# A change to a kernel

A Trainium2 kernel in raw Bass. Each change is traced through the code before it is run; then its result is given, and at the end why.

## The inputs

From the reference program:

~~~python
kernel_name = 'mk_adj_ffn_d1_adj_256_29fe9d'
_drawn_inputs = setup_inputs
def setup_inputs(seed: int = 0):
    np.random.seed(seed)
    _w = jnp.asarray
    def _rec_inputs():
        import jax
        import jax.numpy as jnp
        _gk = jax.random.key(seed)
        x = -0.0005207 + 1.001 * jax.random.normal(jax.random.fold_in(_gk, 1), (8192, 256), jnp.float32)
        _a = jax.random.bernoulli(jax.random.fold_in(_gk, 2), 0.000488281, (8192, 8192))
        adj = _a.astype(jnp.int32)
        return x, adj
    x, adj = _rec_inputs()
    def _L0_gnn_setup():
        import jax, jax.numpy as jnp
        import numpy as np
        ALPHA = 0.2
        MASK_VAL = -9000000000000000.0
        key = jax.random.key(seed)
        k1, k2, k3, k4 = jax.random.split(key, 4)
        N, Fin, Fout = (8192, 256, 256)
        h = jax.random.normal(k1, (N, Fin), dtype=jnp.float32)
        adj = jax.random.randint(k2, (N, N), 0, 2, dtype=jnp.int32)
        W = jax.random.normal(k3, (Fin, Fout), dtype=jnp.float32) * 0.06
        a = jax.random.normal(k4, (2 * Fout, 1), dtype=jnp.float32) * 0.06
        return {'h': h, 'adj': adj, 'W': W, 'a': a}
    _L0_gnn_all = _L0_gnn_setup()
    _L0_gnn_in = {k: v for k, v in _L0_gnn_all.items() if k in ('W', 'a', )}
    del _L0_gnn_all
    def _L0_ffn_setup():
        import jax, jax.numpy as jnp
        import numpy as np
        B, K, D = (512, 16, 256)
        E = 32
        H = int(D * 0.25)
        key = jax.random.key(seed)
        ks = jax.random.split(key, 7)
        d_rs = D ** (-0.5)
        h_rs = H ** (-0.5)
        x = jax.random.normal(ks[0], (B, K, D), dtype=jnp.float32)
        router_w = jax.random.uniform(ks[1], (E, D), jnp.float32, -d_rs, d_rs)
        router_b = jax.random.uniform(ks[2], (E,), jnp.float32, -d_rs, d_rs)
        W1 = jax.random.uniform(ks[3], (E, D, H), jnp.float32, -h_rs, h_rs)
        b1 = jax.random.uniform(ks[4], (E, H), jnp.float32, -h_rs, h_rs)
        W2 = jax.random.uniform(ks[5], (E, H, D), jnp.float32, -d_rs, d_rs)
        b2 = jax.random.uniform(ks[6], (E, D), jnp.float32, -d_rs, d_rs)
        return {'x': x, 'router_w': router_w, 'router_b': router_b, 'W1': W1, 'b1': b1, 'W2': W2, 'b2': b2}
    _L0_ffn_all = _L0_ffn_setup()
    _L0_ffn_in = {k: v for k, v in _L0_ffn_all.items() if k in ('router_w', 'router_b', 'W1', 'b1', 'W2', 'b2', )}
    del _L0_ffn_all
    return {
        "x": x,
        "adj": adj,
        "L0_gnn_W": _L0_gnn_in["W"],
        "L0_gnn_a": _L0_gnn_in["a"],
        "L0_ffn_router_w": _L0_ffn_in["router_w"],
        "L0_ffn_router_b": _L0_ffn_in["router_b"],
        "L0_ffn_W1": _L0_ffn_in["W1"],
        "L0_ffn_b1": _L0_ffn_in["b1"],
        "L0_ffn_W2": _L0_ffn_in["W2"],
        "L0_ffn_b2": _L0_ffn_in["b2"],
    }
def setup_inputs(seed=0):
    import zlib
    import numpy as np
    out = dict(_drawn_inputs(seed))
    spreads = {}
    factors = {'L0_ffn_b1': 6.415}
    for name, (base, spread) in spreads.items():
        noise = np.random.default_rng([zlib.crc32(name.encode()), seed]).standard_normal(out[name].shape)
        drawn = base * np.exp(spread * noise) if base else spread * noise
        out[name] = jnp.asarray(drawn.astype(out[name].dtype))
    for name, factor in factors.items():
        out[name] = (out[name] * factor).astype(out[name].dtype)
    return out
~~~

## The kernel

This version passes the check below. Parts that the changes do not touch are left out, as marked.

~~~python
import concourse.bass as bass
from concourse import mybir
from collections import namedtuple
from contextlib import ExitStack
P = 128
D = 256
DH = D // P
E = 32
H = 64
ROW = 260
Q = 4
TOP = 8
K = 16
# ... lines 14 to 20 stand in the diff
ALPHA = 0.2
MASK_VAL = -9000000000000000.0
NO_TOKEN = 1.0e6
Does = namedtuple("Does", "ahead search decode attend fetch prepare load post place")
def gat_moe(nc, x, adj, gW, ga, rw, rb, W1, b1, W2, b2, out, table, region):
    f32, i32, u32 = mybir.dt.float32, mybir.dt.int32, mybir.dt.uint32
    bf16, f8 = mybir.dt.bfloat16, mybir.dt.float8e4
    ALU, ACT, AX = mybir.AluOpType, mybir.ActivationFunctionType, mybir.AxisListType
    N = x.shape[0]
    NS = N // P
    LAG = NS // GROUP
    C = N // Q
    WORDS = C // FOLD
    CAND = K * FOLD
    UNIT = 4096
    NONE_WORD = 2.75 - 2 ** FOLD
# ... lines 37 to 43 stand in the diff
            return ctx.enter_context(nc.sbuf_tensor(name, shape, dt))
        def ps(name, shape, dt=f32):
            return ctx.enter_context(nc.psum_tensor(name, shape, dt))
        def sem(name):
            return ctx.enter_context(nc.semaphore(name))
        ident = sb("ident", [P, P])
        ones_f = sb("ones_f", [P, P])
        ones_b = sb("ones_b", [P, P], bf16)
        before = sb("before", [P, P], bf16)
# ... lines 53 to 55 left out
        fields = sb("fields", [P, K, FOLD + 1], i32)
        code_base = sb("code_base", [P, K, FOLD])
        expert_no = sb("expert_no", [P, E])
# ... lines 59 to 65 stand in the diff
        tail_no = sb("tail_no", [P, KT])
        upto = sb("upto", [P, P], bf16)
        minus_half = sb("minus_half", [P, GROUP])
        part_no = sb("part_no", [P, 1])
        pad_row = sb("pad_row", [P, ROW])
        w_aug = sb("w_aug", [P, DH, D + 2])
        w_raw = sb("w_raw", [P, DH, D])
        w_t = sb("w_t", [P, DH, D])
        a_sb = sb("a_sb", [P, DH, 2])
# ... lines 75 to 84 stand in the diff
        ve = sb("ve", [P, GROUP])
        rs = sb("rs", [P, GROUP])
# ... lines 87 to 105 left out
        keys = sb("keys", [P, NS, K])
        tails = sb("tails", [P, NS], bf16)
# ... lines 108 to 118 left out
        most_tail = sb("most_tail", [1, 1])
        most_words = sb("most_words", [P, Q])
        idx = [sb(f"idx{i}", [P, GATHERS], u32) for i in range(2)]
        G_all = sb("G_all", [P, 2 * GROUP, ROW])
# ... lines 123 to 126 left out
        mx = sb("mx", [P, 1])
        nmx = sb("nmx", [P, 1])
# ... lines 129 to 145 left out
        lidx = sb("lidx", [P, TOP], u32)
        ef = sb("ef", [P, 1])
        oh = sb("oh", [P, E], bf16)
        count = sb("count", [P, E])
        c2 = sb("c2", [P, E])
        c3 = sb("c3", [P, E])
        posf = sb("posf", [P, 1])
# ... lines 153 to 183 stand in the diff
        psT = ps("psT", [P, 512])
        psL = ps("psL", [P, 512])
        psC = psL
        psXn = [psT, psO[0]]
        psX = [psF[0], psW[0]]
        psH = [psL, psW[1]]
        const_in = sem("const_in")
        ffn_in = sem("ffn_in")
        consts = sem("consts")
# ... lines 193 to 198 left out
        pl_rs = sem("pl_rs")
        v_xn = sem("v_xn")
# ... lines 201 to 214 left out
        a_tail = sem("a_tail")
# ... lines 216 to 219 left out
        v_slot = sem("v_slot")
# ... lines 221 to 231 left out
        v_post = sem("v_post")
        v_place = sem("v_place")
# ... lines 234 to 241 left out
        v_flag = sem("v_flag")
        pe_flag = sem("pe_flag")
# ... lines 244 to 246 left out
        d_pe = sem("d_pe")
        d_a = sem("d_a")
# ... lines 249 to 266 stand in the diff
        VS = 5
        VT = 4
        def groups(eng, step):
            def pair(i):
                for par in range(2):
                    step(i * 2 + par, par, i, i * 2 + par > 0, i * 2 + par + 1 < LAG)
            pair(0)
            if LAG > 4:
# ... lines 275 to 282 left out
        def rounds(eng, step):
            def peeled(u0, u1):
                for u in range(u0, u1):
                    step(u, u % 2, does(u))
            def loop(u0, u1):
                if u1 > u0:
                    with eng.Fori(u0 // 2, u1 // 2) as i:
                        for par in range(2):
                            step(i * 2 + par, par, does(u0))
            peeled(0, 4)
            loop(4, NS - LAG - 2)
            peeled(max(4, NS - LAG - 2), NS - LAG + 2)
            loop(NS - LAG + 2, NS - 2)
            peeled(NS - 2, NS + 2)
        def dense_strips(eng, step):
            with eng.Fori(0, NS // 2) as i:
                for par in range(2):
# ... lines 300 to 310 stand in the diff
                    if not isinstance(i, int) or 0 <= i - lag < BLOCKS:
                        stage(i - lag, (r - lag) % RING, turn if lag <= r else turn - 1)
            eng.wait_ge(v_plan, PLAN_STEPS)
            eng.nop(nofuse=True)
            steps = eng.value_load(steps_i[0:1, 0:1], min_val=1, max_val=BLOCKS + TAIL)
            for r in range(RING):
                step(r, r, 0)
            with eng.Fori(1, TURNS) as turn:
                with eng.If(steps > turn * RING):
                    for r in range(RING):
                        step(turn * RING + r, r, turn)
            with eng.If(steps > TURNS * RING):
                for i in range(TURNS * RING, BLOCKS + TAIL):
# ... lines 324 to 336 stand in the diff
            def load_group(g, par, i):
                sp.wait_ge(v_xn, g * GROUP + GROUP)
                sp.nop(nofuse=True)
                sp.dma_start(xg[par][:, :, :],
                             x[bass.ds(g * GROUP * P, GROUP * P), :].rearrange("(r p) d -> p r d", p=P)
                             ).then_inc(xg_in[par], 16)
            def load_strip(t):
                for q in range(Q):
                    sp.wait_ge(a_sg, t * Q + q + 1)
                    sp.nop(nofuse=True)
                    sp.dma_start(raw[q], adj[bass.ds(t * P, P), q * C:(q + 1) * C]).then_inc(raw_in[q], 16)
            def load_x(v, par):
                sp.wait_ge(v_post, v * VP + 3)
                sp.nop(nofuse=True)
                sp.dma_start(xr[par][:, :], x[bass.ds(v * P, P), :]).then_inc(xr_in[par], 16)
            def group(g, par, i, behind, ahead):
                load_group(g, par, i)
# ... lines 354 to 384 stand in the diff
            flag = sp.value_load(flag_i[0:1, 0:1], min_val=0, max_val=4 * P)
            with sp.If(flag > 0):
                def dense(t, par):
                    with sp.Fori(0, NS) as b:
                        sp.wait_ge(d_v, t * DV_STRIP + b * DV_A + 1)
                        sp.nop(nofuse=True)
                        sp.dma_start(adj_block[:, :], adj[bass.ds(t * P, P), bass.ds(b * P, P)]).then_inc(d_in, 16)
                        sp.wait_ge(d_in, (t * NS + b) * 16 + 16)
                        sp.nop(nofuse=True)
                    with sp.Fori(0, NS) as b:
                        sp.wait_ge(d_v, t * DV_STRIP + NS * DV_A + 2 + b * 2 + 1)
                        sp.nop(nofuse=True)
                        sp.dma_start(G[0][:, 0, :], table[bass.ds(b * P, P), :]).then_inc(d_wh, 16)
                        sp.wait_ge(d_wh, (t * NS + b) * 16 + 16)
                        sp.nop(nofuse=True)
                    sp.wait_ge(v_post, (t + NS) * VP + 3)
                    sp.nop(nofuse=True)
                    sp.dma_start(xr[par][:, :], x[bass.ds(t * P, P), :]).then_inc(xr_in[par], 16)
                dense_strips(sp, dense)
                sp.wait_ge(sc_out[0], 16 * NS)
# ... lines 405 to 416 stand in the diff
            sp.wait_ge(sc_out[0], 8 * NS)
            sp.nop(nofuse=True)
            sp.wait_ge(sc_out[1], 8 * NS)
            sp.nop(nofuse=True)
            def load_block(b, r, turn):
                row = sp.value_load(plan_i[0:1, bass.ds(b, 1)], min_val=0, max_val=NULL_ROW)
                sp.wait_ge(v_y, b + 1)
                sp.nop(nofuse=True)
                sp.dma_start(xb[r][:, :], region[bass.ds(row, P), :]).then_inc(xb_in[r], 16)
            blocks_loop(sp, [(load_block, 0)])
        @block.gpsimd
        def _(pool):
# ... lines 429 to 440 left out
            pool.iota(slot_no[:, :], [[1, P]], base=0, channel_multiplier=0,
                      allow_small_or_imprecise_dtypes=True).then_inc(consts, 1)
            pool.iota(row_code[:, :], [[1, P]], base=1, channel_multiplier=0,
                      allow_small_or_imprecise_dtypes=True).then_inc(consts, 1)
            pool.iota(tail_no[:, :], [[1, KT]], base=0, channel_multiplier=0,
                      allow_small_or_imprecise_dtypes=True).then_inc(consts, 1)
            for par in range(2):
                pool.iota(tail_row[par][:, KT + 2:KT + 3], [[0, 1]], base=1, channel_multiplier=1,
                          allow_small_or_imprecise_dtypes=True).then_inc(consts, 1)
            pool.iota(code_base[:, :, :], [[0, K], [-WORDS, FOLD]], base=N, channel_multiplier=0,
# ... lines 451 to 458 stand in the diff
            pool.iota(token_no[:, :], [[P, NS]], base=0, channel_multiplier=1,
                      allow_small_or_imprecise_dtypes=True).then_inc(consts, 1)
            pool.iota(part_no[:, :], [[0, 1]], base=0, channel_multiplier=1,
                      allow_small_or_imprecise_dtypes=True).then_inc(consts, 1)
            pool.wait_ge(v_const, 11)
            pool.nop(nofuse=True)
            for par in range(2):
                pool.dma_start(table[N:N + 1, par * (ROW // 2):(par + 1) * (ROW // 2)],
                               pad_row[0:1, 0:ROW // 2]).then_inc(tab_out[par], 16)
            def inverse_stds(g):
                pool.wait_ge(v_var, g + 1)
                pool.nop(nofuse=True)
# ... lines 471 to 476 stand in the diff
            def group(g, par, i, behind, ahead):
                if ahead:
                    inverse_stds(g + 1)
                pool.wait_ge(v_wh, g * GROUP + GROUP + 2)
                pool.nop(nofuse=True)
                pool.dma_start(table[bass.ds(g * GROUP * P, GROUP * P), :].rearrange("(r p) d -> p r d", p=P),
# ... lines 483 to 495 left out
            def gather(par, k0, k1, done):
                for k in range(k0, k1):
                    pool.indirect_dma_start(
                        out=G[par][:, k, :], out_offset=None, in_=table[:, :],
                        in_offset=bass.IndirectOffsetOnAxis(ap=idx[par][:, k:k + 1], axis=0),
                        bounds_check=mean_row if k == 0 else last_row, oob_is_err=False).then_inc(done[par], 16)
# ... lines 502 to 534 left out
            pool.wait_ge(v_flag, 6)
            pool.nop(nofuse=True)
            flag = pool.value_load(flag_i[0:1, 0:1], min_val=0, max_val=4 * P)
            with pool.If(flag > 0):
                def dense(t, par):
# ... lines 540 to 563 stand in the diff
            with nc.allow_non_contiguous_dma(reason="two small vectors"):
                act.dma_start(a_sb[:, :, 0:1], ga[D:2 * D, :].rearrange("(h p) o -> p h o", p=P)).then_inc(const_in, 16)
# ... lines 566 to 638 left out
            with act.If(flag > 0):
                def dense(t, par):
                    with act.Fori(0, NS) as b:
                        act.wait_ge(d_v, t * DV_STRIP + NS * DV_A + 2 + b * 2 + 1)
                        act.activation(diag[:, 1, :], scores[:, bass.ds(b * P, P)], ACT.Exp, bias=nmx[:, 0:1],
                                       accum_out=dsum[:, bass.ds(b, 1)]).then_inc(d_a, 1)
                    act.wait_ge(d_v, (t + 1) * DV_STRIP + 1)
                    act.wait_ge(v_post, (t + NS) * VP + 2 * VP)
                    act.activation(hh[:, :], dacc[:, :], ACT.Copy, scale=rden[0][:, 0:1]).then_inc(a_h, 1)
# ... lines 648 to 654 stand in the diff
                               ACT.Copy).then_inc(a_xb, 1)
            def copy_w1(b, r, turn):
# ... lines 657 to 670 stand in the diff
        def _(v):
            v.sem_inc(v_wh, 2)
            v.sem_inc(v_xn, 2 * GROUP)
            v.sem_inc(v_top, Q)
            v.sem_inc(v_post, 2 * VP)
            v.sem_inc(v_place, VE)
            v.sem_inc(v_y, RING)
# ... lines 678 to 681 left out
            half = WORDS // 2
            for q in range(Q):
                v.memset(word_no[P // 2:P, q, :], q * C / UNIT)
            v.memset(most_words[:, :], NONE_WORD).then_inc(v_const, 1)
# ... lines 686 to 699 stand in the diff
            for k in range(2):
                v.tensor_scalar(word_no[0:P // 2, :, k * half:(k + 1) * half],
                                slot_no[0:P // 2, 0:half].unsqueeze(1).to_broadcast([P // 2, Q, half]),
                                float(k * half), 1.0 / UNIT, ALU.add, ALU.mult).then_inc(v_fold_w, 1)
# ... lines 704 to 732 left out
            def decode_words(t):
                at = t * VD
# ... lines 735 to 737 left out
            def decode_bits(t):
                at = t * VD
# ... lines 740 to 742 left out
            def decode_columns(t):
                at = t * VD
# ... lines 745 to 797 left out
            def prepare(g, par, i, behind, ahead):
# ... lines 799 to 827 left out
                table_rows(g, par, i, GROUP - 2)
                table_rows(g, par, i, GROUP - 1)
                search(g, 0)
                search(g, 1)
                v.wait_ge(v_wh, g * GROUP + GROUP + 2)
                v.tensor_copy(s2[:, bass.ds(g * GROUP, GROUP)], table_rows_sb[par][:, :, D])
                v.tensor_copy(s1[:, bass.ds(g * GROUP, GROUP)], table_rows_sb[par][:, :, D + 1]).then_inc(v_s, 1)
# ... lines 835 to 841 stand in the diff
            v.wait_ge(a_xT, 2 * NS + 4)
            v.tensor_reduce(xmean[:, :], xsum[:, :, :], AX.X, ALU.add).then_inc(v_w, 1)
            v.wait_ge(v_w, 3 * DH + 2)
            v.tensor_scalar(xmean[:, :], xmean[:, :], 1.0 / N, None, ALU.mult).then_inc(v_w, 1)
            v.wait_ge(pe_w, DH + 3)
            v.tensor_copy(mean_sb[:, 0:D + 1], psW[0][0:1, 0:D + 1]).then_inc(v_wh, 1)
            v.wait_ge(v_s, LAG)
# ... lines 849 to 862 left out
            def rows_of_slots(u, par):
                at = u * VT
# ... lines 865 to 883 left out
            def softmax(u, par):
                at = u * VS
# ... lines 886 to 971 left out
            def post_all(w, par, i16, strip):
# ... lines 973 to 983 left out
                place_one_hot(w)
# ... lines 985 to 990 stand in the diff
                return (w - par) * 8
            def step(u, par, do):
                t, w, y = u + LAG, u - 1, u - 2
# ... lines 994 to 996 left out
                if do.attend:
                    slot_scores(u, par, half_up(u, par) * GATHERS)
# ... lines 999 to 1051 left out
                    post_norm(w, 1 - par)
                if do.place:
# ... lines 1054 to 1070 stand in the diff
                v.wait_ge(v_place, NS * VE + VE)
                v.tensor_copy(count[:, :], region_base[:, :])
                v.engine_nop().then_inc(d_v, 1)
                def dense(t, par):
                    A = t * DV_STRIP + 1
                    with v.Fori(0, NS) as b:
                        at = A + b * DV_A
                        v.tensor_scalar(diag[:, 0, :], ident[:, :], s2[:, bass.ds(b, 1)], None, ALU.mult).then_inc(d_v, 1)
                        v.wait_ge(d_in, (t * NS + b) * 16 + 16)
                        v.tensor_scalar(diag[:, 2, :], adj_block[:, :], 0.0, None, ALU.is_gt).then_inc(d_v, 1)
# ... lines 1081 to 1092 left out
                    at = A + NS * DV_A
# ... lines 1094 to 1102 left out
                    v.wait_ge(d_v, at + 2 + 2 * NS)
                    v.tensor_reduce(den[:, :], dsum[:, :], AX.X, ALU.add)
# ... lines 1105 to 1109 left out
            def planned(ins):
                nonlocal n
# ... lines 1112 to 1133 stand in the diff
                                               op0=ALU.mult, op1=ALU.add, accum_out=plan[:, col:col + 1])))
            pick(1, le, nbf)
            v.wait_ge(v_plan, planned(v.tensor_scalar(plan[:, 2:3], plan[:, 1:2], part_no[:, 0:1], -float(P), ALU.subtract, ALU.mult)))
# ... lines 1137 to 1156 stand in the diff
            assert n == PLAN_STEPS
            def block_norm(b, r, turn):
                v.wait_ge(xb_in[r], turn * 16 + 16)
                if not isinstance(b, int) or b >= 2:
                    v.wait_ge(pe_xb, b - 1)
                v.tensor_scalar(xnb[r % 2][:, :], xb[r][:, 0:D], xb[r][:, D:D + 1], xb[r][:, D + 1:D + 2],
# ... lines 1163 to 1178 stand in the diff
            pe.sem_inc(pe_wh, 2)
            pe.sem_inc(pe_o, 2)
            pe.sem_inc(pe_lg, 1)
# ... lines 1182 to 1188 stand in the diff
                    pe.wait_ge(v_w, fh)
                    pe.nop(nofuse=True)
                for kh in range(DH):
                    mm = pe.transpose(psT[:, kh * P:(kh + 1) * P], w_raw[:, kh, fh * P:(fh + 1) * P], ident[:, :])
                mm.then_inc(pe_w, 1)
            pe.wait_ge(v_w, DH)
            pe.nop(nofuse=True)
            for kh in range(DH):
                for fh in range(DH):
                    mm = pe.matmul(psL[:, 2 * kh:2 * kh + 2], w_t[:, fh, kh * P:(kh + 1) * P], a_sb[:, fh, :],
                                   start=(fh == 0), stop=(fh == DH - 1))
            mm.then_inc(pe_w, 1)
            for h in range(DH):
                mm = pe.transpose(psW[0][:, h * E:(h + 1) * E], rw_sb[:, h * P:(h + 1) * P], ident[0:E, 0:E])
            mm.then_inc(pe_w, 1)
            pe.wait_ge(v_w, 3 * DH)
            def transposes(s, r):
# ... lines 1206 to 1208 left out
                for h in range(DH):
                    mm = pe.transpose(psXn[r % 2][:, h * P:(h + 1) * P], xn[r % 2][:, h * P:(h + 1) * P], ident[:, :])
                mm.then_inc(pe_xT, 1)
            def table_rows(s, r):
# ... lines 1213 to 1215 left out
                for h in range(DH):
                    mm = pe.matmul(psW[r % 2][:, 0:D + 2], xT[r % 2][:, h, :], w_aug[:, h, :],
# ... lines 1218 to 1242 left out
            for h in range(DH):
                mm = pe.matmul(psW[0][0:1, 0:D + 2], xmean[:, h:h + 1], w_aug[:, h, :],
# ... lines 1245 to 1278 left out
            def post_transposes(w):
# ... lines 1280 to 1282 left out
                for h in range(DH):
                    mm = pe.transpose(psT[:, h * P:(h + 1) * P], xn2[:, h * P:(h + 1) * P], ident[:, :])
                mm.then_inc(pe_t2, 1)
            def logits(w):
# ... lines 1287 to 1289 left out
                for h in range(DH):
                    mm = pe.matmul(psL[:, 0:E], xT2[:, h, :], rw_t[:, h, :], start=(h == 0), stop=(h == DH - 1))
                mm.then_inc(pe_lg, 1)
            def ranks(w):
# ... lines 1294 to 1299 stand in the diff
                tail_slots(u, u)
            def step(u, par, do):
                if do.attend:
                    tail_scores(u, par)
                if do.search:
                    fold(u + LAG, par, 0)
# ... lines 1306 to 1312 left out
                if do.search:
                    fold(u + LAG, par, 1)
                if do.prepare:
                    tail_slots(u + 2, par)
                if do.place:
# ... lines 1318 to 1328 stand in the diff
                def dense(t, par):
                    with pe.Fori(0, NS) as b:
                        pe.wait_ge(d_v, t * DV_STRIP + 1 + b * DV_A + 1)
                        pe.matmul(psC[:, 0:P], ones_f[:, :], diag[:, 0, :], start=True, stop=True).then_inc(d_pe, 1)
                    with pe.Fori(0, NS) as b:
# ... lines 1334 to 1344 left out
            for j, col in ((0, 6), (1, 0)):
                mm = pe.matmul(psC[0:1, j * P:(j + 1) * P], plan[:, col:col + 1], ident[:, :], start=True, stop=True)
            mm.then_inc(pe_plan, 1)
            def block_transposes(b, r, turn):
                pe.wait_ge(v_xb, b + 1)
                for h in range(DH):
                    mm = pe.transpose(psX[r % 2][:, h * P:(h + 1) * P], xnb[r % 2][:, h * P:(h + 1) * P], ident[:, :])
                mm.then_inc(pe_xb, 1)
# ... lines 1353 to 1368 stand in the diff
def kernel(**inputs):
    import numpy as np
# ... lines 1371 to 1384 left out
~~~

## The check

Each version is built for the chip and then run in the instruction-level simulator with its race detector on. The run must end, and the outputs must be finite and agree with the reference within bounds. A version can fail by a data race, a semaphore race, a deadlock, NaN or inf, wrong values, a read of memory that it has not written, or a refusal by the build. The simulator fills memory that was never written with NaN and refuses most reads of bytes that still belong to an earlier tile.

## Change 1, to the kernel above

~~~diff
--- before.py
+++ after.py
@@ -14,7 +14,9 @@
 KD = 5
 KT = K - KD
 GATHERS = KD + 1
-RING = 6
+RING = 12
+STORES = 3
+TAIL = 3
 FOLD = 8
 GROUP = 8
 EPS = 1e-5
@@ -37,7 +39,7 @@
     SPAN = N + 2 * P
     BLOCKS = NS + E - 1
     NULL_ROW = E // 2 * SPAN
-    assert RING % 2 == 0 and 2 * GROUP >= GROUP + GATHERS and BLOCKS // RING <= E and LAG % 2 == 0 and NS % (2 * GROUP) == 0 and NS >= LAG + 4 and 3 * RING <= BLOCKS <= P
+    assert RING % STORES == 0 and RING % 2 == 0 and TAIL % STORES == 0 and 2 * GROUP >= GROUP + GATHERS and BLOCKS // RING <= E and LAG % 2 == 0 and NS % (2 * GROUP) == 0 and NS >= LAG + 4 and 3 * RING <= BLOCKS <= P
     ctx = ExitStack()
     with ctx:
         def sb(name, shape, dt=f32):
@@ -59,7 +61,8 @@
         region_base = sb("region_base", [P, E])
         direction = sb("direction", [P, E])
         first_block = sb("first_block", [P, E])
-        pad_shift = sb("pad_shift", [P, E])
+        tokens = sb("tokens", [P, E])
+        lead = sb("lead", [P, E])
         token_no = sb("token_no", [P, NS])
         slot_no = sb("slot_no", [P, P])
         row_code = sb("row_code", [P, P])
@@ -75,10 +78,9 @@
         rw_sb = sb("rw_sb", [E, D])
         rw_t = sb("rw_t", [P, DH, E])
         rb_sb = sb("rb_sb", [P, E])
-        w1_sb = sb("w1_sb", [P, E, DH, H])
-        b1_t = sb("b1_t", [H, E])
-        w2_sb = sb("w2_sb", [H + 1, E, D])
-        w1_flat = w1_sb[:, :, :, :].rearrange("p e h n -> p (e h n)")
+        w1_sb = sb("w1_sb", [P, E, DH * H + 1])
+        w2_sb = sb("w2_sb", [P, E, D])
+        w1_flat = w1_sb[:, :, :].rearrange("p e n -> p (e n)")
         xg = [w1_flat[:, i * GROUP * D:(i + 1) * GROUP * D].rearrange("p (r d) -> p r d", r=GROUP) for i in range(2)]
         st = sb("st", [P, GROUP, 6])
         mv = sb("mv", [P, GROUP, 2])
@@ -153,31 +155,28 @@
         posu = [sb(f"posu{i}", [P, 1], u32) for i in range(2)]
         nbi = sb("nbi", [P, E], i32)
         nbj = sb("nbj", [P, E], i32)
-        nbf = sb("nbf", [P, E])
-        cum = [sb(f"cum{i}", [P, E]) for i in range(2)]
+        cum = [sb(f"cum{i}", [P, E // 2 + E]) for i in range(3)]
         le = sb("le", [P, E])
         le2 = sb("le2", [P, E])
         plan = sb("plan", [P, 8])
         plan_i = sb("plan_i", [1, 2 * P], i32)
-        pad_i = sb("pad_i", [1, E], i32)
         steps_f = sb("steps_f", [1, 2])
         turn_of = sb("turn_of", [1, E])
-        steps_i = sb("steps_i", [1, 4], i32)
+        steps_i = sb("steps_i", [1, 2], i32)
         scores = raw_all[:, :].bitcast(f32)
         adj_block = sb("adj_block", [P, P], i32)
         dsum = sb("dsum", [P, NS])
         dacc = sb("dacc", [P, D])
+        flagm = sb("flagm", [P, 2])
         flagc = sb("flagc", [P, 2])
         flag_i = sb("flag_i", [1, 2], i32)
         xb = [sb(f"xb{i}", [P, ROW]) for i in range(RING)]
         xnb = [sb(f"xnb{i}", [P, D]) for i in range(2)]
         xTb = [sb(f"xTb{i}", [P, DH, P]) for i in range(2)]
-        w1_b = [sb(f"w1_b{i}", [P, DH, P]) for i in range(2)]
-        b1_b = [sb(f"b1_b{i}", [H, 1]) for i in range(2)]
-        w2_b = [sb(f"w2_b{i}", [P, D]) for i in range(2)]
+        w1_b = [sb(f"w1_b{i}", [P, H + P]) for i in range(2)]
         hT = [sb(f"hT{i}", [P, P]) for i in range(2)]
-        yb = [sb(f"yb{i}", [P, D]) for i in range(2)]
-        tok = [sb(f"tok{i}", [P, 1], u32) for i in range(2)]
+        yb = [sb(f"yb{i}", [P, D]) for i in range(STORES)]
+        tok = [sb(f"tok{i}", [P, 1], u32) for i in range(STORES)]
         psF = [ps(f"psF{i}", [P, 512]) for i in range(2)]
         psW = [ps(f"psW{i}", [P, 512]) for i in range(2)]
         psO = [ps(f"psO{i}", [P, 512]) for i in range(2)]
@@ -249,18 +248,17 @@
         v_plan = sem("v_plan")
         pe_plan = sem("pe_plan")
         pad_out = sem("pad_out")
-        pad_out_pool = sem("pad_out_pool")
         xb_in = [sem(f"xb_in{i}") for i in range(RING)]
         v_xb = sem("v_xb")
         pe_xb = sem("pe_xb")
         a_xb = sem("a_xb")
-        v_w2 = sem("v_w2")
+        w2_zero = sem("w2_zero")
         a_w1 = sem("a_w1")
         pe_h = sem("pe_h")
         a_hT = sem("a_hT")
         pe_y = sem("pe_y")
         v_y = sem("v_y")
-        y_out = [sem(f"y_out{i}") for i in range(2)]
+        y_out = [sem(f"y_out{i}") for i in range(STORES)]
         VP = 8
         VE = 9
         VD = 12
@@ -300,11 +298,9 @@
                     step(i * 2 + par, par)
         DV_A = 7
         DV_STRIP = NS * DV_A + 2 + NS * 2 + 1
-        PLAN_PADS = 2
-        PLAN_ROWS = PLAN_PADS + 27
-        PLAN_STEPS = PLAN_ROWS + 8
+        PLAN_ROWS = 24
+        PLAN_STEPS = PLAN_ROWS + 7
         TURNS = BLOCKS // RING
-        TAIL = 3
         def blocks_loop(eng, stages):
             def step(i, r, turn):
                 for stage, lag in stages:
@@ -324,13 +320,6 @@
                     step(i, i % RING, i // RING)
             return steps
         block = ctx.enter_context(nc.Block())
-        def pad_experts(eng, first, end, done):
-            eng.wait_ge(v_plan, PLAN_PADS)
-            eng.nop(nofuse=True)
-            with eng.Fori(first // 2, end // 2) as pair:
-                rows = [eng.value_load(pad_i[0:1, bass.ds(pair * 2 + k, 1)], min_val=0, max_val=NULL_ROW) for k in range(2)]
-                for row in rows:
-                    eng.dma_start(region[bass.ds(row, P), :], pad_row[:, :]).then_inc(done, 16)
         @block.sync
         def _(sp):
             sp.dma_start(w_raw[:, :, :], gW.rearrange("(h p) n -> p h n", p=P)).then_inc(const_in, 16)
@@ -354,31 +343,33 @@
                 load_strip(g)
             groups(sp, group)
             load_strip(LAG)
-            def load_weights(u):
-                sp.wait_ge(v_post, (u - 1) * VP + 3)
-                sp.nop(nofuse=True)
-                half = E // 2
-                if u < NS:
-                    e = (u - NS + 2) * half
-                    sp.dma_start(w2_sb[0:H, e:e + half, :], W2[e:e + half].rearrange("e k n -> k e n")).then_inc(ffn_in, 16)
-                if u == NS - 1:
+            def load_weights(part):
+                if part == 0:
+                    sp.wait_ge(v_xn, NS + 2 * GROUP)
+                    sp.nop(nofuse=True)
+                    sp.wait_ge(w2_zero, 1)
+                    sp.nop(nofuse=True)
                     sp.dma_start(w2_sb[H:H + 1, :, :], b2.rearrange("(o e) n -> o e n", o=1)).then_inc(ffn_in, 16)
                     with nc.allow_non_contiguous_dma(reason="a small matrix, transposed"):
-                        sp.dma_start(b1_t[:, :], b1.rearrange("e n -> n e")).then_inc(ffn_in, 16)
-                sp.wait_ge(v_xn, NS + 2 * GROUP)
-                sp.nop(nofuse=True)
-                quarter = E // 4
-                for part in {NS - 1: (0,), NS: (1,), NS + 1: (2, 3)}.get(u, ()):
-                    e = part * quarter
-                    sp.dma_start(w1_sb[:, e:e + quarter, :, :].rearrange("p e h n -> p (e h) n"),
-                                 W1[e:e + quarter].rearrange("e (h p) n -> p (e h) n", p=P)).then_inc(ffn_in, 16)
+                        sp.dma_start(w1_sb[0:H, :, DH * H], b1.rearrange("e n -> n e")).then_inc(ffn_in, 16)
+                quarter = E // LAG
+                e = part * quarter
+                sp.dma_start(w2_sb[0:H, e:e + quarter, :], W2[e:e + quarter].rearrange("e k n -> k e n")).then_inc(ffn_in, 16)
+                for h in range(DH):
+                    sp.dma_start(w1_sb[:, e:e + quarter, h * H:(h + 1) * H],
+                                 W1[e:e + quarter, h * P:(h + 1) * P, :].rearrange("e p n -> p e n")).then_inc(ffn_in, 16)
+            def load_pads(part):
+                for e in range(part * E // LAG, (part + 1) * E // LAG):
+                    at = e // 2 * SPAN + e % 2 * (SPAN - P)
+                    sp.dma_start(region[at:at + P, :], pad_row[:, :]).then_inc(pad_out, 16)
             def step(u, par, do):
                 if do.ahead:
                     load_strip(u + LAG + 1)
                 if do.load:
                     load_x(u, par)
-                if isinstance(u, int) and u >= NS - 2:
-                    load_weights(u)
+                if isinstance(u, int) and NS - LAG <= u < NS:
+                    load_weights(u - NS + LAG)
+                    load_pads(u - NS + LAG)
             rounds(sp, step)
             sp.wait_ge(v_flag, 6)
             sp.nop(nofuse=True)
@@ -405,12 +396,9 @@
                 sp.nop(nofuse=True)
                 sp.wait_ge(sc_out[1], 16 * NS)
                 sp.nop(nofuse=True)
-            pad_experts(sp, 0, 10, pad_out)
             sp.wait_ge(v_plan, PLAN_STEPS)
             sp.nop(nofuse=True)
-            sp.wait_ge(pad_out, 16 * 20)
-            sp.nop(nofuse=True)
-            sp.wait_ge(pad_out_pool, 16 * (E - 20))
+            sp.wait_ge(pad_out, 16 * E)
             sp.nop(nofuse=True)
             sp.wait_ge(null_out, 16)
             sp.nop(nofuse=True)
@@ -451,8 +439,8 @@
                       allow_small_or_imprecise_dtypes=True).then_inc(consts, 1)
             pool.iota(expert_no[:, :], [[1, E]], base=0, channel_multiplier=0,
                       allow_small_or_imprecise_dtypes=True).then_inc(consts, 1)
-            for tile, at, step_odd in ((region_base, 0, SPAN - 1), (direction, 1, -2),
-                                       (first_block, 0, SPAN - P), (pad_shift, 0, 1 - P)):
+            for tile, at, step_odd in ((region_base, P, SPAN - 2 * P - 1), (direction, 1, -2),
+                                       (first_block, P, SPAN - 3 * P)):
                 by_pair = SPAN if tile in (region_base, first_block) else 0
                 pool.iota(tile[:, :], [[by_pair, E // 2], [step_odd, 2]], base=at, channel_multiplier=0,
                           allow_small_or_imprecise_dtypes=True).then_inc(consts, 1)
@@ -471,6 +459,11 @@
                 pool.tensor_tensor(rs[:, :], ve[:, :], minus_half[:, :], ALU.pow).then_inc(pl_rs, 1)
             inverse_stds(0)
             pool.dma_start(region[NULL_ROW:NULL_ROW + P, :], pad_row[:, :]).then_inc(null_out, 16)
+            pool.wait_ge(pl_rs, 1)
+            pool.nop(nofuse=True)
+            pool.memset(w2_sb[H:P, :, :], 0.0).then_inc(w2_zero, 1)
+            pool.wait_ge(w2_zero, 1)
+            pool.nop(nofuse=True)
             last_row = pool.to_reg(N - 1)
             mean_row = pool.to_reg(N)
             last_region_row = pool.to_reg(NULL_ROW - 1)
@@ -540,24 +533,22 @@
                     inverse_std(t + NS, par)
                     scatter(t + NS, par)
                 dense_strips(pool, dense)
-            pad_experts(pool, 20, E, pad_out_pool)
             def store_block(b, r, turn):
                 pool.wait_ge(v_y, b + 1 + RING)
                 pool.nop(nofuse=True)
                 pool.indirect_dma_start(
-                    out=out[:, :], out_offset=bass.IndirectOffsetOnAxis(ap=tok[r % 2][:, 0:1], axis=0),
-                    in_=yb[r % 2][:, :], in_offset=None, bounds_check=last_row, oob_is_err=False
-                ).then_inc(y_out[r % 2], 16)
+                    out=out[:, :], out_offset=bass.IndirectOffsetOnAxis(ap=tok[r % STORES][:, 0:1], axis=0),
+                    in_=yb[r % STORES][:, :], in_offset=None, bounds_check=last_row, oob_is_err=False
+                ).then_inc(y_out[r % STORES], 16)
             steps = blocks_loop(pool, [(store_block, TAIL)])
             with pool.If(steps > TURNS * RING):
-                pool.wait_ge(y_out[0], 16 * ((BLOCKS + 1) // 2))
-                pool.nop(nofuse=True)
-                pool.wait_ge(y_out[1], 16 * (BLOCKS // 2))
-                pool.nop(nofuse=True)
+                for k in range(STORES):
+                    pool.wait_ge(y_out[k], 16 * ((BLOCKS + STORES - 1 - k) // STORES))
+                    pool.nop(nofuse=True)
             with pool.If(steps < TURNS * RING + 1):
-                for par in range(2):
-                    rows_out = pool.value_load(steps_i[0:1, 1 + par:2 + par], min_val=16, max_val=16 * BLOCKS)
-                    pool.wait_ge(y_out[par], rows_out)
+                rows_out = pool.value_load(steps_i[0:1, 1:2], min_val=16, max_val=16 * BLOCKS)
+                for k in range(STORES):
+                    pool.wait_ge(y_out[k], rows_out)
                     pool.nop(nofuse=True)
         @block.scalar
         def _(act):
@@ -648,7 +639,6 @@
                     elu_exp(t + NS)
                     transposes2(t + NS)
                 dense_strips(act, dense)
-            pad_experts(act, 10, 20, pad_out)
             def copy_xT(b, r, turn):
                 act.wait_ge(pe_xb, b + 1)
                 act.activation(xTb[r % 2][:, :, :].rearrange("p h n -> p (h n)"), psX[r % 2][:, 0:D],
@@ -657,14 +647,14 @@
                 e = act.value_load(plan_i[0:1, bass.ds(b + P, 1)], min_val=0, max_val=E - 1)
                 if not isinstance(b, int) or b >= 2:
                     act.wait_ge(a_hT, b - 1)
-                act.activation(b1_b[r % 2][:, :], b1_t[:, bass.ds(e, 1)], ACT.Copy)
-                act.activation(w1_b[r % 2][:, :, 0:H],
-                               w1_sb[:, bass.ds(e, 1), :, :].rearrange("p o h n -> p (o h) n"), ACT.Copy).then_inc(a_w1, 1)
+                act.activation(w1_b[r % 2][:, 0:DH * H + 1], w1_sb[:, bass.ds(e, 1), :].rearrange("p o n -> p (o n)"),
+                               ACT.Copy).then_inc(a_w1, 1)
             def hidden(b, r, turn):
                 act.wait_ge(pe_h, b + 1)
                 act.wait_ge(a_w1, b + 1)
-                act.activation(hT[r % 2][0:H, :], psH[r % 2][0:H, 0:P], ACT.Relu, bias=b1_b[r % 2][:, :]).then_inc(a_hT, 1)
-            act.wait_ge(ffn_in, 16 * 8)
+                act.activation(hT[r % 2][0:H, :], psH[r % 2][0:H, 0:P], ACT.Relu,
+                               bias=w1_b[r % 2][0:H, DH * H:DH * H + 1]).then_inc(a_hT, 1)
+            act.wait_ge(ffn_in, 16 * (2 + 3 * LAG))
             act.wait_ge(v_plan, PLAN_STEPS)
             blocks_loop(act, [(copy_xT, 1), (hidden, 2), (copy_w1, 0)])
         @block.vector
@@ -686,14 +676,17 @@
             v.memset(pad_row[:, 0:D + 2], 0.0)
             v.memset(pad_row[:, D + 2:ROW], NO_TOKEN)
             v.memset(pen[:, :], 0.0)
+            for i in range(3):
+                v.memset(cum[i][:, :], 0.0)
             v.memset(mean_sb[:, :], 0.0)
             for par in range(2):
                 v.memset(x1[par][:, :], 0.0)
                 v.memset(hT[par][:, :], 1.0)
-                v.memset(w1_b[par][:, :, :], 0.0)
-                v.memset(w2_b[par][:, :], 0.0)
+                v.memset(w1_b[par][:, :], 0.0)
+            v.memset(w1_sb[:, E - 1, DH * H:DH * H + 1], 0.0)
             v.memset(slot_s[:, :], 0.0).then_inc(v_const, 1)
-            v.wait_ge(consts, 20)
+            v.memset(G_all[:, :, :], 0.0)
+            v.wait_ge(consts, 19)
             v.tensor_copy(count[:, :], region_base[:, :]).then_inc(v_const, 1)
             for j in range(FOLD):
                 v.tensor_scalar(fold_w[:, j, :], ident[:, :], float(1 << j), None, ALU.mult, saturate=False)
@@ -835,7 +828,6 @@
             for r in range(GROUP):
                 group_stats(0, 0, 0, r)
             group_variances(0)
-            v.memset(G_all[:, :, :], 0.0)
             groups(v, prepare)
             search(LAG - 1, 2)
             search(LAG - 1, 3)
@@ -985,6 +977,18 @@
                 place_ranks(w)
                 place_pick(w)
                 place_position(w, par)
+            def flag_parts():
+                v.tensor_reduce(flagm[:, 0:1], keys[:, :, K - 1], AX.X, ALU.max).then_inc(v_flag, 1)
+                v.tensor_reduce(flagm[:, 1:2], most_words[:, :], AX.X, ALU.max).then_inc(v_flag, 1)
+                v.wait_ge(v_flag, 2)
+                v.tensor_scalar(flagc[:, 0:1], flagm[:, 0:1], 0.0, None, ALU.is_gt).then_inc(v_flag, 1)
+                v.tensor_scalar(flagc[:, 1:2], flagm[:, 1:2], NONE_WORD, None, ALU.is_gt).then_inc(v_flag, 1)
+            def flag_sum():
+                v.wait_ge(pe_flag, 1)
+                v.tensor_reduce(most_tail[:, :], psC[0:1, P:P + NS], AX.X, ALU.max).then_inc(v_flag, 1)
+                v.wait_ge(v_flag, 5)
+                v.scalar_tensor_tensor(out=flag_i[0:1, 0:1], in0=most_tail[:, :], scalar=float(P), in1=psC[0:1, 2 * P:2 * P + 1],
+                                       op0=ALU.is_gt, op1=ALU.add).then_inc(v_flag, 1)
             def half_up(u, par):
                 return (u - par) * 8 + 16
             def half_done(w, par):
@@ -1054,17 +1058,11 @@
                     place_ranks(y)
                     place_pick(y)
                     place_position(y, par)
+                if isinstance(u, int) and u == NS - 1:
+                    flag_parts()
+                if isinstance(u, int) and u == NS:
+                    flag_sum()
             rounds(v, step)
-            v.tensor_reduce(mx[:, :], keys[:, :, K - 1], AX.X, ALU.max).then_inc(v_flag, 1)
-            v.tensor_reduce(nmx[:, :], most_words[:, :], AX.X, ALU.max).then_inc(v_flag, 1)
-            v.wait_ge(v_flag, 2)
-            v.tensor_scalar(flagc[:, 0:1], mx[:, :], 0.0, None, ALU.is_gt).then_inc(v_flag, 1)
-            v.tensor_scalar(flagc[:, 1:2], nmx[:, :], NONE_WORD, None, ALU.is_gt).then_inc(v_flag, 1)
-            v.wait_ge(pe_flag, 1)
-            v.tensor_reduce(most_tail[:, :], psC[0:1, P:P + NS], AX.X, ALU.max).then_inc(v_flag, 1)
-            v.wait_ge(v_flag, 5)
-            v.scalar_tensor_tensor(out=flag_i[0:1, 0:1], in0=most_tail[:, :], scalar=float(P), in1=psL[0:1, 0:1],
-                                   op0=ALU.is_gt, op1=ALU.add).then_inc(v_flag, 1)
             v.wait_ge(v_flag, 6)
             flag = v.value_load(flag_i[0:1, 0:1], min_val=0, max_val=4 * P)
             with v.If(flag > 0):
@@ -1112,22 +1110,21 @@
                 n += 1
                 ins.then_inc(v_plan, 1)
                 return n
-            v.wait_ge(v_plan, planned(v.tensor_tensor(cum[0][:, :], count[:, :], pad_shift[:, :], ALU.add)))
-            v.wait_ge(v_plan, planned(v.tensor_copy(pad_i[:, :], cum[0][0:1, :])))
-            assert n == PLAN_PADS
-            v.wait_ge(v_plan, planned(v.tensor_tensor(nbf[:, :], count[:, :], region_base[:, :], ALU.subtract)))
-            v.wait_ge(v_plan, planned(v.tensor_tensor(nbf[:, :], nbf[:, :], direction[:, :], ALU.mult)))
-            v.wait_ge(v_plan, planned(v.tensor_scalar(nbi[:, :], nbf[:, :], float(P - 1), None, ALU.add)))
+            margin = E // 2
+            sums = [c[:, margin:margin + E] for c in cum]
+            nbf = sums[0]
+            v.wait_ge(v_plan, planned(v.tensor_tensor(tokens[:, :], count[:, :], region_base[:, :], ALU.subtract)))
+            v.wait_ge(v_plan, planned(v.tensor_tensor(tokens[:, :], tokens[:, :], direction[:, :], ALU.mult)))
+            v.wait_ge(v_plan, planned(v.tensor_scalar(nbi[:, :], tokens[:, :], float(P - 1), None, ALU.add)))
             v.wait_ge(v_plan, planned(v.tensor_scalar(nbj[:, :], nbi[:, :], 7, None, ALU.arith_shift_right)))
             v.wait_ge(v_plan, planned(v.tensor_copy(nbf[:, :], nbj[:, :])))
-            v.wait_ge(v_plan, planned(v.tensor_copy(cum[0][:, :], nbj[:, :])))
             src = 0
             for shift in (1, 2, 4, 8, 16):
-                v.wait_ge(v_plan, planned(v.tensor_copy(cum[1 - src][:, 0:shift], cum[src][:, 0:shift])))
-                v.wait_ge(v_plan, planned(v.tensor_tensor(cum[1 - src][:, shift:E], cum[src][:, shift:E], cum[src][:, 0:E - shift],
+                dst = 2 if src == 1 else 1
+                v.wait_ge(v_plan, planned(v.tensor_tensor(sums[dst][:, :], sums[src][:, :], cum[src][:, margin - shift:margin - shift + E],
                                         ALU.add)))
-                src = 1 - src
-            v.wait_ge(v_plan, planned(v.tensor_scalar(le[:, :], cum[src][:, :], part_no[:, 0:1], None, ALU.is_le)))
+                src = dst
+            v.wait_ge(v_plan, planned(v.tensor_scalar(le[:, :], sums[src][:, :], part_no[:, 0:1], None, ALU.is_le)))
             v.wait_ge(v_plan, planned(v.tensor_reduce(plan[:, 0:1], le[:, :], AX.X, ALU.add)))
             def pick(col, row, of):
                 v.wait_ge(v_plan, planned(v.tensor_tensor_reduce(out=le2[:, :], in0=row[:, :], in1=of[:, :], scale=1.0, scalar=0.0,
@@ -1137,20 +1134,22 @@
             v.wait_ge(v_plan, planned(v.tensor_scalar(le[:, :], expert_no[:, :], plan[:, 0:1], None, ALU.is_equal)))
             pick(3, le, direction)
             pick(4, le, first_block)
+            v.wait_ge(v_plan, planned(v.scalar_tensor_tensor(out=lead[:, :], in0=nbf[:, :], scalar=float(P), in1=tokens[:, :],
+                                                             op0=ALU.mult, op1=ALU.subtract)))
+            pick(7, le, lead)
+            v.wait_ge(v_plan, planned(v.tensor_tensor(plan[:, 2:3], plan[:, 2:3], plan[:, 7:8], ALU.subtract)))
             v.wait_ge(v_plan, planned(v.tensor_scalar(plan[:, 5:6], plan[:, 0:1], float(E), float(NULL_ROW), ALU.is_ge, ALU.mult)))
             v.wait_ge(v_plan, planned(v.tensor_tensor(plan[:, 2:3], plan[:, 2:3], plan[:, 3:4], ALU.mult)))
             v.wait_ge(v_plan, planned(v.tensor_tensor(plan[:, 4:5], plan[:, 4:5], plan[:, 5:6], ALU.add)))
             v.wait_ge(v_plan, planned(v.tensor_tensor(plan[:, 6:7], plan[:, 2:3], plan[:, 4:5], ALU.add)))
             assert n == PLAN_ROWS
-            v.wait_ge(v_plan, planned(v.tensor_scalar(steps_f[:, 0:1], cum[src][0:1, E - 1:E], float(TAIL), None, ALU.add)))
+            v.wait_ge(v_plan, planned(v.tensor_scalar(steps_f[:, 0:1], sums[src][0:1, E - 1:E], float(TAIL), None, ALU.add)))
             v.wait_ge(v_plan, planned(v.tensor_scalar(turn_of[:, :], expert_no[0:1, :], float(RING), steps_f[:, 0:1],
                                                       ALU.mult, ALU.is_lt)))
             v.wait_ge(v_plan, planned(v.tensor_reduce(steps_f[:, 1:2], turn_of[:, 0:TURNS], AX.X, ALU.add)))
             v.wait_ge(v_plan, planned(v.tensor_copy(steps_i[:, 0:1], steps_f[:, 0:1])))
-            for par in range(2):
-                stored = (RING - TAIL + 1 - par) // 2
-                v.wait_ge(v_plan, planned(v.tensor_scalar(steps_i[:, 1 + par:2 + par], steps_f[:, 1:2], 16.0 * RING / 2,
-                                                          16.0 * (stored - RING // 2), ALU.mult, ALU.add)))
+            v.wait_ge(v_plan, planned(v.tensor_scalar(steps_i[:, 1:2], steps_f[:, 1:2], 16.0 * RING / STORES,
+                                                      -16.0 * TAIL / STORES, ALU.mult, ALU.add)))
             v.wait_ge(pe_plan, 1)
             v.wait_ge(v_plan, planned(v.tensor_copy(plan_i[:, 0:P], psC[0:1, 0:P])))
             v.wait_ge(v_plan, planned(v.tensor_scalar(plan_i[:, P:2 * P], psC[0:1, P:2 * P], float(E - 1), None, ALU.min)))
@@ -1163,16 +1162,12 @@
                                 ALU.subtract, ALU.mult).then_inc(v_xb, 1)
             def block_rows(b, r, turn):
                 v.wait_ge(pe_y, b + 1)
-                if not isinstance(b, int) or b > 1:
-                    v.wait_ge(y_out[r % 2], (b - r % 2) * 8)
-                v.tensor_copy(tok[r % 2][:, :], xb[r][:, D + 2:D + 3])
-                v.scalar_tensor_tensor(out=yb[r % 2][:, :], in0=psO[r % 2][:, 0:D], scalar=0.0, in1=xb[r][:, 0:D],
+                if not isinstance(b, int) or b >= STORES:
+                    v.wait_ge(y_out[r % STORES], turn * (16 * RING // STORES) + r // STORES * 16)
+                v.tensor_copy(tok[r % STORES][:, :], xb[r][:, D + 2:D + 3])
+                v.scalar_tensor_tensor(out=yb[r % STORES][:, :], in0=psO[r % 2][:, 0:D], scalar=0.0, in1=xb[r][:, 0:D],
                                        op0=ALU.max, op1=ALU.add).then_inc(v_y, 1)
-            def copy_w2(b, r, turn):
-                e = v.value_load(plan_i[0:1, bass.ds(b + P, 1)], min_val=0, max_val=E - 1)
-                v.tensor_copy(w2_b[r % 2][0:H + 1, :], w2_sb[:, bass.ds(e, 1), :].rearrange("p o n -> p (o n)")).then_inc(v_w2, 1)
-            v.wait_ge(ffn_in, 16 * 8)
-            blocks_loop(v, [(copy_w2, 2), (block_norm, 0), (block_rows, 3)])
+            blocks_loop(v, [(block_norm, 0), (block_rows, 3)])
         @block.tensor
         def _(pe):
             pe.sem_inc(pe_xT, 2)
@@ -1182,7 +1177,7 @@
             pe.sem_inc(pe_slot, 2)
             pe.sem_inc(pe_fold, 4)
             pe.wait_ge(const_in, 16 * 5)
-            pe.wait_ge(consts, 20)
+            pe.wait_ge(consts, 19)
             pe.nop(nofuse=True)
             for fh in range(DH):
                 if fh:
@@ -1294,6 +1289,13 @@
                 pe.wait_ge(v_place, w * VE + VE + 5)
                 pe.matmul(psC[:, 2 * E:3 * E], before[:, :], oh[:, :], start=True, stop=True)
                 pe.matmul(psC[:, 3 * E:4 * E], ones_b[:, :], oh[:, :], start=True, stop=True).then_inc(pe_cum, 1)
+            def flag_counts():
+                pe.wait_ge(v_flag, 4)
+                pe.wait_ge(a_tail, 2 * NS)
+                pe.nop(nofuse=True)
+                pe.matmul(psC[0:1, 2 * P:2 * P + 1], flagc[:, 0:1], ones_f[:, 0:1], start=True, stop=False)
+                pe.matmul(psC[0:1, 2 * P:2 * P + 1], flagc[:, 1:2], ones_f[:, 0:1], start=False, stop=True)
+                pe.matmul(psC[0:1, P:P + NS], ones_b[:, 0:1], tails[:, :], start=True, stop=True).then_inc(pe_flag, 1)
             pe.wait_ge(v_w, 3 * DH + 1)
             for u in range(2):
                 tail_ends(u)
@@ -1318,11 +1320,9 @@
                     ranks(u - 2)
                 if do.post:
                     post_transposes(u - 1)
+                if isinstance(u, int) and u == NS:
+                    flag_counts()
             rounds(pe, step)
-            pe.wait_ge(v_flag, 4)
-            pe.matmul(psL[0:1, 0:1], flagc[:, 0:1], ones_f[:, 0:1], start=True, stop=False)
-            pe.matmul(psL[0:1, 0:1], flagc[:, 1:2], ones_f[:, 0:1], start=False, stop=True)
-            pe.matmul(psC[0:1, P:P + NS], ones_b[:, 0:1], tails[:, :], start=True, stop=True).then_inc(pe_flag, 1)
             pe.wait_ge(v_flag, 6)
             flag = pe.value_load(flag_i[0:1, 0:1], min_val=0, max_val=4 * P)
             with pe.If(flag > 0):
@@ -1353,16 +1353,17 @@
             def block_hidden(b, r, turn):
                 pe.wait_ge(a_xb, b + 1)
                 for h in range(DH):
-                    mm = pe.matmul(psH[r % 2][:, 0:P], w1_b[r % 2][:, h, :], xTb[r % 2][:, h, :],
+                    mm = pe.matmul(psH[r % 2][:, 0:P], w1_b[r % 2][:, h * H:h * H + P], xTb[r % 2][:, h, :],
                                    start=(h == 0), stop=(h == DH - 1))
                 mm.then_inc(pe_h, 1)
             def block_output(b, r, turn):
+                e = pe.value_load(plan_i[0:1, bass.ds(b + P, 1)], min_val=0, max_val=E - 1)
                 pe.wait_ge(a_hT, b + 1)
-                if isinstance(b, int) and b + 2 >= BLOCKS:
-                    pe.wait_ge(v_w2, b + 1)
-                    pe.nop(nofuse=True)
-                pe.matmul(psO[r % 2][:, 0:D], hT[r % 2][:, :], w2_b[r % 2][:, :],
+                pe.wait_ge(v_y, b + RING - 1)
+                pe.nop(nofuse=True)
+                pe.matmul(psO[r % 2][:, 0:D], hT[r % 2][:, :], w2_sb[:, bass.ds(e, 1), :].rearrange("p o n -> p (o n)"),
                           start=True, stop=True).then_inc(pe_y, 1)
+            pe.wait_ge(ffn_in, 16 * (2 + 3 * LAG))
             blocks_loop(pe, [(block_transposes, 1), (block_hidden, 2), (block_output, 3)])
 _INS = ["x", "adj", "L0_gnn_W", "L0_gnn_a", "L0_ffn_router_w", "L0_ffn_router_b",
         "L0_ffn_W1", "L0_ffn_b1", "L0_ffn_W2", "L0_ffn_b2"]
~~~

### Trace

1. The hunks in order.
- Constants: `RING` 6→12, new `STORES = 3`, `TAIL = 3` moved to the top, and asserts on them.
- Tiles: `tokens`, `lead`, `flagm` are new. `w1_sb` becomes [128,32,129] with the bias in column 128. `w2_sb` becomes 128 partitions. There are three `cum` with a margin, three `yb`/`tok`, and `w1_b` is 192 wide. `b1_t`, `w2_b`, `b1_b`, `pad_shift`, `pad_i` go.
- Semaphores: `pad_out_pool` and `v_w2` go, `w2_zero` comes, `y_out` has three.
- SP: weights and pads load at u = 56..63.
- Pool: one iota fewer, new bases, a memset of `w2_sb`, stores over three slots.
- ACT: one copy brings W1 and b1; pads go.
- Vector: memsets move, flag code moves into the rounds, the plan is rewritten, `copy_w2` goes.
- PE: `flag_counts` at u = 64, and `w2_sb` is read directly.

2. Numbers: N=8192, NS=64, LAG=8, E=32, BLOCKS=32+63=95, SPAN=8448, TURNS=7. The asserts hold: 12%3=0, 12%2=0, 3%3=0, 95//12=7, 36≤95≤128.

3. Does the plan count match? Three token steps, `nbj` and `nbf` give 5. Five shifts give 10, `le` 11, the reduce 12, pick(1) 13, column 2 14. `le` is_equal is 15, picks 3 and 4 are 17, `lead` 18, pick(7) 19, subtract 20, then four more: 24 = `PLAN_ROWS`. After it: `steps_f`, `turn_of`, reduce, two `steps_i`, two `plan_i` = 7. Total 31 = `PLAN_STEPS`.

4. Prefix sum: src runs 0→1→2→1→2→1, and `sums[0]` (`nbf`) is never overwritten. The read starts at `margin - shift` ≥ 0, and the 16 margin columns were zeroed by `v.memset(cum[i][:, :], 0.0)`. Every dependent step waits on `v_plan`. Correct.

5. Do blocks and pads agree? Even experts start at row P and grow up; odd ones start at P+SPAN-2P-1 = SPAN-P-1 and grow down. A pair holds N rows between the two pads. `lead` = 128·nbf − tokens, 0 to 127.
Even block j starts at P+128j−lead ≥ 1; odd at SPAN−2P−128j+lead, and the top `lead` rows of odd block 0 fall in [SPAN-P, SPAN). `load_pads` writes rows 0..P and SPAN-P..SPAN of each pair, exactly these. Pad rows carry token 1e6, above `last_row`, so the store drops them. Unused plan rows find no expert, take multiplier 0 and get `NULL_ROW`.
Pads and scatters touch disjoint rows. 32 pads give 512 = `16 * E`. Closed.

6. Stores. `block_rows` waits `turn * 64 + r // 3 * 16` on slot r%3. For b=12·turn+r this is 16·(b//3), every earlier store on the slot. b=3: 16. b=50 (turn 4, r 2): 256 = 16·16. b=94: turn 7, r 10, 448+48=496=16·31. Correct.
End: m executed turns issue 12m−3 stores, 4m−1 per slot. The constant is 64m−16. The full tail expects 32, 32, 31, as 95 blocks give.

7. xb ring: `load_block` waits `v_y >= b + 1`. `v_y` starts at 12, so block b−12 has finished. `block_output` waits `b + RING - 1` = b+11, so block b−2 is out of `psO[r % 2]`. At b=0 the value 12 already passes. No cycle.

8. Weights. `ffn_in`: b2 and b1 give 2, eight parts of three give 24; both waiters use 26.
Is `w2_sb` wholly written? Pool zeroes H:P, then SP waits `w2_zero` before b2 lands in row 64, and W2 fills 0:64. `hT` rows 64..127 are 1.0, so row 64 adds b2 and the others add zero. Correct.
`w1_sb`: ACT copies all 128 partitions of 129 columns, and b1 fills only 64 rows of column 128. The `xg` views cover flat 0..4095, so the lower rows hold finite x for e ≤ 30 (3998). e=31's column is flat 4127, outside, and has its own memset. Loads wait `v_xn` ≥ 80, 16+64, so the views are no longer read.

9. `block_hidden` takes columns 0:128 and 64:192 of the 192. Rows 64..127 of the result are mixed but finite, and only 0:H is read. The bias lies in `w1_b` column 128, rows 0:H. `copy_w1` waits `a_hT >= b - 1`, so hidden(b−2) has consumed both. Legal and ordered.

10. consts: four iotas become three, and the printed waits go 20→19. `v_const` keeps its increments. `G_all` is zeroed earlier, before later Vector work that gates the gathers (left out). `flagm` takes the place of `mx` and `nmx`.

11. Flags. `flag_parts` runs at u=63, with searches finished near u=55, and gives `v_flag` 1..4. PE at u=64 waits 4 and `a_tail` 128; Vector then waits `pe_flag` and gives 5, 6. PE's earlier work in step 64 needs one_hot(62) and post_norm(63), both ahead of `flag_sum`, so there is no deadlock.
Columns: `flag_counts` writes psC 256 and 128..191. Logits use 0..31 and ranks 64..127, so no bytes overlap. The two-matmul group on column 256 closes before the tail matmul with `start=True`, so clearing bits harms nothing. Only one input of the final operation is in PSUM.

12. The bank: is `flag_counts` ordered against Vector reads of the same bank? Vector's step 64 calls post_norm(63) before `place_ranks(y)` with y=62, which takes the ranks. PE can run `post_transposes(63)` and then `flag_counts`; `v_flag` 4 is from step 63. The printed lines do not order these matmuls after that read in the bank, and logits(63) may likewise meet `flag_sum`. The Trainium skill's PSUM page calls two engines in one bank and quadrant at once a collision, even at other columns. The waits in logits, post_transposes and the place helpers are left out, so this stays open.

13. Space: six more xb rows add 6240 B; `w2_b`, `w1_b` and others give back about 2.7 KB against yb's 1 KB and small tiles. Growth is near 5 KB; the total cannot be formed because many tiles are left out.

14. Weighing: plan, regions, ring, stores and weights close with numbers. The riskiest access is the flag matmul into psC at u=64. Its bytes are disjoint and its inputs are awaited by `v_flag` 4 and `a_tail`, but bank exclusion against the place(62) reads is not shown. A pass is the likelier forecast, with a bank conflict as the main alternative.

Verdict before the run: it passes the check (chance of passing: 66 in 100).

### Result

The version failed with a data race.

~~~text
PsumBankConflict: PSUM bank conflict (core 0): PE WRITE(psL) and the earlier DVE READ(psL) both use PSUM bank 7, partitions 0-31, and nothing orders them: the earlier instruction is DVE instruction #3843 and engine PE is only synchronized with DVE instructions through #3841.
Prior Instruction I-6856 : DVE TensorTensor out=[dt.float32@count_set:[[32, 128], [1, 32]]] in=[dt.float32@psL_set+96:[[512, 128], [1, 32]], dt.float32@count_set:[[32, 128], [1, 32]]] op=AluOpType.add  update:S[v_place]++1
Current Instruction I-9418 :  PE Matmult out=[dt.float32@psL_set+256:[[512, 1], [1, 1]]] in=[dt.float32@ones_f_set:[[128, 128], [1, 1]], dt.float32@flagc_set:[[2, 128], [1, 1]]] start_tensor_calc=True stop_tensor_calc=False tile_size=(128, 32) tile_position=(0, 0) 
~~~

## Trying a fix

Step 12 found it: in `flag_counts`, the PE write psL+256 passes `place_ranks(62)`'s DVE read of psL+96, #3843, beyond #3841. A wait for `NS * VE` orders that read; waiting `v_flag` 6 afterwards also keeps `logits(63)` behind `flag_sum`'s reads of the same bank.

~~~diff
--- before.py
+++ after.py
@@ -1292,4 +1292,5 @@
             def flag_counts():
                 pe.wait_ge(v_flag, 4)
+                pe.wait_ge(v_place, NS * VE)
                 pe.wait_ge(a_tail, 2 * NS)
                 pe.nop(nofuse=True)
@@ -1297,4 +1298,6 @@
                 pe.matmul(psC[0:1, 2 * P:2 * P + 1], flagc[:, 1:2], ones_f[:, 0:1], start=False, stop=True)
                 pe.matmul(psC[0:1, P:P + NS], ones_b[:, 0:1], tails[:, :], start=True, stop=True).then_inc(pe_flag, 1)
+                pe.wait_ge(v_flag, 6)
+                pe.nop(nofuse=True)
             pe.wait_ge(v_w, 3 * DH + 1)
             for u in range(2):
~~~

`v_place` starts at 9 and gains 9 per strip, so place(62) ends at 576 = `NS * VE`. Vector reaches that before `flag_sum`, and `ranks(62)` and `post_transposes(63)` precede the wait on PE, so no cycle forms. The second wait needs only `pe_flag`, already raised. No tile or count changes. The remaining risk is a fault in the rewritten block phase that this early stop hid; its printed counts and waits close, so a pass is likely. Chance of passing: 80 in 100.

The patched version deadlocked.

~~~text
DeadlockException: Deadlock detected!
simulate(): machine quiescent with 7 timeline(s) still parked — deadlock:
  The program has branches, so an instruction said to be still to come may never run.
  Core 0: ACT is stuck at I-3292 (EventSemaphore, just before kernel.py:311): ffn_in (Sem101) is 224 and must be >= 416. Everything found on this core that adds to it has run; SP I-519 (DMACopy, kernel.py:359) is the last in program order.
  Core 0: SP is stuck at I-743 (EventSemaphore): pad_out (Sem169) is 256 and must be >= 512. Everything found on this core that adds to it has run; SP I-523 (DMACopy, kernel.py:364) is the last in program order.
  Core 0: PE is stuck at I-9625 (EventSemaphore, just before kernel.py:311): ffn_in (Sem101) is 224 and must be >= 416. Everything found on this core that adds to it has run; SP I-519 (DMACopy, kernel.py:359) is the last in program order.
[cut]
~~~

### A second try, on top of the first

The bank conflict is gone; the run now reaches a fault it hid. SP's new load lines demand `isinstance(u, int)` for u 56..63, but `rounds` peels only 54..57 and 62..65; its `loop(NS - LAG + 2, NS - 2)` runs 58..61 with a register index. Parts 2 to 5 are therefore never issued. Counting confirms it: four parts give 2 + 4 * 3 = 14 increments of 16, the reported 224, against 26 * 16 = 416; four pads per part give 16 * 16 = 256 on `pad_out`, against 512. Steps 1 and 8 of the trace assumed eight parts. The printed message is cut after ACT, SP and PE. All eight parts must be issued. Giving each peeled round two parts suffices and leaves every other engine's loops alone; the flag code at 63 and 64 is peeled already.

~~~diff
--- before.py
+++ after.py
@@ -369,6 +369,8 @@
                     load_x(u, par)
                 if isinstance(u, int) and NS - LAG <= u < NS:
-                    load_weights(u - NS + LAG)
-                    load_pads(u - NS + LAG)
+                    for k in range(2):
+                        part = (u - NS + LAG) % (LAG // 2) * 2 + k
+                        load_weights(part)
+                        load_pads(part)
             rounds(sp, step)
             sp.wait_ge(v_flag, 6)
~~~

Rounds 56, 57, 62 and 63 give remainders 0, 1, 2 and 3, hence parts 0 to 7 once each. `ffn_in` then reaches 416 and `pad_out` 512. Part 0 still comes first, behind `v_xn` and `w2_zero`, and the destinations stay disjoint. No tile or semaphore changes. The block phase runs for the first time, so an ordering or value fault in the new stores or weights may still show; the recounted waits make a pass likely. Chance of passing: 79 in 100.

The patched version passed the check.

The patched version passed the simulator's check; it was not run on a chip. The patch cures both faults, but no run tested the wait for `v_flag` 6 alone. PE gives up work beside `flag_sum`, and four rounds carry all eight parts of the loads.

Corrections: "printed counts and waits close" was false for `ffn_in` and `pad_out`; "peels only 54..57 and 62..65" omits `peeled(0, 4)`. The claims about `logits(63)` and place(62) rest on left-out lines.

## Why change 1 failed

Deciding rule, from the PSUM skill page and the message: two engines in one bank and quadrant must be ordered, even at other columns. Before the change the flag reductions followed `rounds(v, step)`, so `v_flag` 4 covered every place read. On a chip an overlap raises `PSUM_COLLISION` and colliding reads return wrong data.

The second rule, from the code: a test for an int u keeps its body out of every `Fori` round that runs with a register index. Before the change the loads began at `NS - 2`, where all rounds are peeled.

The trace in hindsight. Step 12 named the right pair, "the printed lines do not order these matmuls after that read in the bank", then called it open, and step 14 forecast a pass. Step 11's "no bytes overlap" is true but settles nothing here, for the rule goes by bank and quadrant. The printed order, `post_norm` before `place_ranks` on Vector and `v_flag` 4 set at u=63, already pointed to the gap; the waits in `post_transposes` are left out, and the message confirms it.

Steps 1, 5 and 8 are false on the loads: they took every part and pad as issued. The second run showed the hang that the race had hidden, so step 14 closed regions and weights wrongly. The patched version issues all eight parts.

To carry over. When work on a PSUM bank moves into a loop, find the waits that order it against the other engines' accesses to that bank and quadrant, both before and after it, whatever the columns. Where a step tests `isinstance(u, int)`, list which u are peeled before counting its increments.
